# Attention prologue rescheduled: key-bias split moved to GpSimd, normalisation and gate work reordered on the Vector, Scalar and Tensor engines

A Trainium2 kernel in raw Bass, reviewed for correctness before it was run.

## The reference

~~~python
import numpy as np
import jax
import jax.numpy as jnp
def _softmax(x, axis=-1):
    return jax.nn.softmax(x, axis=axis)
def _gelu(x):
    return jax.nn.gelu(x, approximate=True)
def _silu(x):
    return jax.nn.silu(x)
def _sigmoid(x):
    return jax.nn.sigmoid(x)
def _layernorm(x, axis=-1, eps=1e-05):
    m = jnp.mean(x, axis=axis, keepdims=True)
    v = jnp.var(x, axis=axis, keepdims=True)
    return (x - m) / jnp.sqrt(v + eps)
def _scatter_add(tgt, idx, src, axis=0):
    return tgt.at[idx].add(src)
def _segment_sum(src, seg, n):
    return jax.ops.segment_sum(src, seg, n)
kernel_name = 'mk_adaln_d1_jaxref_r8_e43f67'
def setup_inputs(seed: int=0):
    np.random.seed(seed)
    _w = jnp.asarray
    def _L0_attn_setup():
        import jax, jax.numpy as jnp
        import numpy as np
        EPS = 1e-06
        N_HEADS = 16
        def _heads(t, B, N, H, Dk):
            return t.reshape(B, N, H, Dk).transpose(0, 2, 1, 3)
        key = jax.random.key(seed)
        ks = jax.random.split(key, 5)
        B, N, D = (64, 64, 128)
        x = jax.random.normal(ks[0], (B, N, D), dtype=jnp.float32)
        s = 0.02
        W_q = jax.random.normal(ks[1], (D, D), dtype=jnp.float32) * s
        W_k = jax.random.normal(ks[2], (D, D), dtype=jnp.float32) * s
        W_v = jax.random.normal(ks[3], (D, D), dtype=jnp.float32) * s
        W_o = jax.random.normal(ks[4], (D, D), dtype=jnp.float32) * s
        z = jnp.zeros((D,), dtype=jnp.float32)
        return {'x': x, 'W_q': W_q, 'b_q': z, 'W_k': W_k, 'b_k': z, 'W_v': W_v, 'b_v': z, 'W_o': W_o, 'b_o': z}
    _L0_attn_in = _L0_attn_setup()
    def _L0_ffn_setup():
        import jax, jax.numpy as jnp
        import numpy as np
        B, S, D = (4, 512, 128)
        E, F_EXP = (16, 256)
        F_C = 2.0
        F_SH = 256
        key = jax.random.key(seed)
        ks = jax.random.split(key, 8)
        s = 0.02
        return {'hidden_states': jax.random.normal(ks[0], (B, S, D), jnp.float32), 'gate_w': jax.random.normal(ks[1], (E, D), jnp.float32) * s, 'Wg': jax.random.normal(ks[2], (E, F_EXP, D), jnp.float32) * s, 'Wu': jax.random.normal(ks[3], (E, F_EXP, D), jnp.float32) * s, 'Wd': jax.random.normal(ks[4], (E, D, F_EXP), jnp.float32) * s, 'Ws_g': jax.random.normal(ks[5], (F_SH, D), jnp.float32) * s, 'Ws_u': jax.random.normal(ks[6], (F_SH, D), jnp.float32) * s, 'Ws_d': jax.random.normal(ks[7], (D, F_SH), jnp.float32) * s}
    _L0_ffn_in = _L0_ffn_setup()
    _L0_c = _w((lambda *s: np.random.randn(*s).astype(np.float32) * 0.05)(2, 128))
    _L0_wmod = _w((lambda *s: np.random.randn(*s).astype(np.float32) * 0.05)(128, 6 * 128) * 128 ** (-0.5))
    _d = {'L0_attn_x': _L0_attn_in['x'], 'L0_attn_W_q': _L0_attn_in['W_q'], 'L0_attn_b_q': _L0_attn_in['b_q'], 'L0_attn_W_k': _L0_attn_in['W_k'], 'L0_attn_b_k': _L0_attn_in['b_k'], 'L0_attn_W_v': _L0_attn_in['W_v'], 'L0_attn_b_v': _L0_attn_in['b_v'], 'L0_attn_W_o': _L0_attn_in['W_o'], 'L0_attn_b_o': _L0_attn_in['b_o'], 'L0_ffn_gate_w': _L0_ffn_in['gate_w'], 'L0_ffn_Wg': _L0_ffn_in['Wg'], 'L0_ffn_Wu': _L0_ffn_in['Wu'], 'L0_ffn_Wd': _L0_ffn_in['Wd'], 'L0_ffn_Ws_g': _L0_ffn_in['Ws_g'], 'L0_ffn_Ws_u': _L0_ffn_in['Ws_u'], 'L0_ffn_Ws_d': _L0_ffn_in['Ws_d'], 'L0_c': _L0_c, 'L0_wmod': _L0_wmod}
    _x0 = _d['L0_attn_x']
    _d['L0_attn_x'] = jax.random.normal(jax.random.fold_in(jax.random.key(seed), 1), (2, 1024, 128), dtype=_x0.dtype)
    del _x0
    return _d
def reference(L0_attn_x, L0_attn_W_q, L0_attn_b_q, L0_attn_W_k, L0_attn_b_k, L0_attn_W_v, L0_attn_b_v, L0_attn_W_o, L0_attn_b_o, L0_ffn_gate_w, L0_ffn_Wg, L0_ffn_Wu, L0_ffn_Wd, L0_ffn_Ws_g, L0_ffn_Ws_u, L0_ffn_Ws_d, L0_c, L0_wmod):
    def _L0_attn_ref(x, W_q, b_q, W_k, b_k, W_v, b_v, W_o, b_o):
        import jax, jax.numpy as jnp
        import numpy as np
        EPS = 1e-06
        N_HEADS = 16
        def _heads(t, B, N, H, Dk):
            return t.reshape(B, N, H, Dk).transpose(0, 2, 1, 3)
        B, N, Dm = x.shape
        H = N_HEADS
        Dk = Dm // H
        q = _heads(x @ W_q.T + b_q, B, N, H, Dk)
        k = _heads(x @ W_k.T + b_k, B, N, H, Dk)
        v = _heads(x @ W_v.T + b_v, B, N, H, Dk)
        dec = jnp.exp(-jnp.arange(N, dtype=jnp.float32) / N)[None, None, :, None]
        qf = jax.nn.relu(q) * dec
        kf = jax.nn.relu(k) * dec
        KV = jnp.einsum('bhnd,bhne->bhde', kf, v)
        Ksum = kf.sum(axis=2)
        denom = jnp.einsum('bhnd,bhd->bhn', qf, Ksum) + EPS
        out = jnp.einsum('bhnd,bhde->bhne', qf, KV) / denom[..., None]
        out = out.transpose(0, 2, 1, 3).reshape(B, N, Dm)
        return out @ W_o.T + b_o
    def _L0_ffn_ref(hidden_states, gate_w, Wg, Wu, Wd, Ws_g, Ws_u, Ws_d):
        import jax, jax.numpy as jnp
        import numpy as np
        B, S, D = (4, 512, 128)
        E, F_EXP = (16, 256)
        F_C = 2.0
        F_SH = 256
        b, s, d = hidden_states.shape
        e = gate_w.shape[0]
        cap = int(s * F_C / e)
        logits = jnp.einsum('bsd,ed->bse', hidden_states, gate_w)
        scores = jax.nn.softmax(logits, axis=-1).transpose(0, 2, 1)
        topk_w, topk_idx = jax.lax.top_k(scores, cap)
        x_tok = jnp.take_along_axis(hidden_states[:, None, :, :], topk_idx[..., None], axis=2)
        g = jnp.einsum('becd,efd->becf', x_tok, Wg)
        u = jnp.einsum('becd,efd->becf', x_tok, Wu)
        h = jax.nn.gelu(g, approximate=False) * u
        eo = jnp.einsum('becf,edf->becd', h, Wd) * topk_w[..., None]
        offs = (jnp.arange(b) * s)[:, None, None]
        flat_idx = (topk_idx + offs).reshape(-1)
        flat = jnp.zeros((b * s, d), hidden_states.dtype)
        flat = flat.at[flat_idx].add(eo.reshape(-1, d))
        out = flat.reshape(b, s, d)
        gs = jnp.einsum('bsd,fd->bsf', hidden_states, Ws_g)
        us = jnp.einsum('bsd,fd->bsf', hidden_states, Ws_u)
        shared = jnp.einsum('bsf,df->bsd', jax.nn.gelu(gs, approximate=False) * us, Ws_d)
        return out + shared
    x = L0_attn_x
    mod = (_silu(L0_c) @ L0_wmod).reshape(L0_c.shape[0], 6, 1, -1)
    sa, ca, ga, sb, cb, gb = (mod[:, 0], mod[:, 1], mod[:, 2], mod[:, 3], mod[:, 4], mod[:, 5])
    ga = (2 * (ga >= 0) - 1) * jnp.maximum(jnp.abs(ga), 0.25)
    gb = (2 * (gb >= 0) - 1) * jnp.maximum(jnp.abs(gb), 0.25)
    h = _layernorm(x, axis=-1) * (1 + ca) + sa
    x = x + ga * _L0_attn_ref(h, L0_attn_W_q, L0_attn_b_q, L0_attn_W_k, L0_attn_b_k, L0_attn_W_v, L0_attn_b_v, L0_attn_W_o, L0_attn_b_o)
    h = _layernorm(x, axis=-1) * (1 + cb) + sb
    x = x + gb * _L0_ffn_ref(h, L0_ffn_gate_w, L0_ffn_Wg, L0_ffn_Wu, L0_ffn_Wd, L0_ffn_Ws_g, L0_ffn_Ws_u, L0_ffn_Ws_d)
    return x
_drawn_inputs = setup_inputs
def setup_inputs(seed=0):
    import zlib
    import numpy as np
    out = dict(_drawn_inputs(seed))
    spreads = {'L0_attn_b_q': (0.0, 0.8),
     'L0_attn_b_k': (0.0, 0.8),
     'L0_attn_b_v': (0.0, 0.8),
     'L0_attn_b_o': (0.0, 0.306)}
    factors = {'L0_attn_W_q': 8.0,
     'L0_attn_W_k': 8.0,
     'L0_attn_W_v': 8.0,
     'L0_attn_W_o': 8.0,
     'L0_ffn_gate_w': 8.0,
     'L0_ffn_Wg': 8.0,
     'L0_ffn_Wu': 8.0,
     'L0_ffn_Wd': 8.0,
     'L0_ffn_Ws_g': 8.0,
     'L0_ffn_Ws_u': 8.0,
     'L0_ffn_Ws_d': 8.0}
    for name, (base, spread) in spreads.items():
        noise = np.random.default_rng([zlib.crc32(name.encode()), seed]).standard_normal(out[name].shape)
        drawn = base * np.exp(spread * noise) if base else spread * noise
        out[name] = jnp.asarray(drawn.astype(out[name].dtype))
    for name, factor in factors.items():
        out[name] = (out[name] * factor).astype(out[name].dtype)
    return out
~~~

## The kernel before

This version passed the check below.

Parts that the change does not touch are left out, as marked.

~~~python
from contextlib import ExitStack
import concourse.bass as bass
from concourse import mybir
P = 128
B, N, D = 2, 1024, 128
H = 16
E, F = 16, 256
CAP = 2 * N // E
FT = F // P
TILES = B * N // P
TPB = N // P
GT = 4
GROUPS = TILES // GT
GPB = GROUPS // B
GN = GT * P
HALF = N // 2
QUARTERS = HALF // P
ROUNDS = CAP // 8
ROWS = 2 * B * E
UNITS = 2 * B
WCOLS = 3 * FT * P
PAIRS = E // 2
PRODUCTS = PAIRS // 2 + 1
WSLOTS = 4
XSLOTS = 2 * UNITS
AHEAD = 6
LN_EPS = 1e-5
F32 = mybir.dt.float32
F32R = mybir.dt.float32r
U32 = mybir.dt.uint32
ALU = mybir.AluOpType
ACT = mybir.ActivationFunctionType
AX_X = mybir.AxisListType.X
EARLY = {"c": (0, B), "bq": (B, B + 1), "eps": (B + 1, B + 2), "wmod": (B + 2, B + 2 + 6 * D)}
ATTN = {"wq": (0, 128), "wk": (128, 256), "wv": (256, 384), "wo": (384, 512), "bv": (512, 640),
        "bo": (640, 768), "gate": (768, 784)}
CONST = {"ident": (0, 128), "flip": (128, 256), "blocks": (256, 384), "heads": (384, 400),
         "dec": (400, 408), "epsdec": (408, 416)}
MOD_SA, MOD_CA, MOD_GA, MOD_SB, MOD_CB, MOD_GB = range(6)
def adaln_moe_block(nc, x, early, attn, bk_row, const, iota, wexp, out):
    xhat_rows = [nc.dram_tensor(f"xhat_rows{b}", [N, D], F32, kind="Internal").ap() for b in range(B)]
    base_rows = [nc.dram_tensor(f"base_rows{b}", [N, D], F32, kind="Internal").ap() for b in range(B)]
    x_v = x.rearrange("b (t p) d -> p (b t) d", p=P)
    out_v = out.rearrange("b (t p) d -> p (b t) d", p=P)
    ctx = ExitStack()
    with ctx:
        def sb(name, shape, dt=F32):
            return ctx.enter_context(nc.sbuf_tensor(name, shape, dt))
        def sem(name):
            return ctx.enter_context(nc.semaphore(name))
        x_sb = sb("x_sb", [P, TILES, D])
        xg = sb("xg", [P, TILES, D])
        early_sb = sb("early_sb", [P, EARLY["wmod"][1]])
        attn_sb = sb("attn_sb", [P, ATTN["gate"][1]])
        const_sb = sb("const_sb", [P, CONST["epsdec"][1]])
        bk_sb = sb("bk_sb", [2, D + 2])
        bk_high = sb("bk_high", [2, D], F32R)
        bk_rest = sb("bk_rest", [2, D])
        bk_parts = sb("bk_parts", [2, D], F32R)
        ones_two = sb("ones_two", [2, P], F32R)
        ones = sb("ones", [P, GN])
        iota_sb = sb("iota_sb", [P, N])
        wshared = sb("wshared", [P, WCOLS])
        wring = sb("wring", [P, WSLOTS, WCOLS])
        exp_c = sb("exp_c", [P, B])
        exp_c1 = sb("exp_c1", [P, B])
        sig_c = sb("sig_c", [P, B])
        silu_c = sb("silu_c", [P, B])
        mod = sb("mod", [P, 6 * B])
        scale_a = sb("scale_a", [P, B])
        scale_b = sb("scale_b", [P, B])
        gate_turned = sb("gate_turned", [P, 2, B])
        gate_sign = sb("gate_sign", [P, 2, B])
        gate_size = sb("gate_size", [P, 2, B])
        gates = sb("gates", [P, 2, B])
        ga_diag = sb("ga_diag", [P, B, P])
        gb_diag = sb("gb_diag", [P, B, P])
        gb_row = sb("gb_row", [P, B, D])
        wo_gated = sb("wo_gated", [P, B, D])
        bo_gated = sb("bo_gated", [P, B, D])
        stats = sb("stats", [P, 2 * TILES, 6])
        moments = sb("moments", [P, 2 * TILES, 2])
        minus_mean = sb("minus_mean", [P, 2 * TILES])
        std = sb("std", [P, 2 * TILES])
        rstd = sb("rstd", [P, 2 * TILES])
        xhat = sb("xhat", [P, TILES, D])
        hT = sb("hT", [P, TILES, P])
        qT = sb("qT", [P, TILES, P])
        k_sb = sb("k_sb", [P, 2, GT, D])
        v_sb = sb("v_sb", [P, 2, GT, D + 1])
# ... lines 91 to 146 left out
        psum = ctx.enter_context(nc.psum_tensor("psum", [P, 8 * GN], F32))
# ... lines 148 to 155 left out
        y_ps = (banks(3), banks(0))
        mod_ps, ga_ps, warm_ps = banks(6), banks(7), banks(3)
        gb_ps, scoresT_ps = banks(5), banks(4)
        def norm_ps(n):
# ... lines 160 to 164 left out
        gu_ps, xeT_ps, eo_ps = room[0:2], room[2], room[3]
        x_in = [sem(f"x_in{g}") for g in range(GROUPS)]
        early_in, attn_in, const_in, bk_in = sem("early_in"), sem("attn_in"), sem("const_in"), sem("bk_in")
        bk_steps = sem("bk_steps")
        iota_in, shared_in = sem("iota_in"), sem("shared_in")
        w_in = [sem(f"w_in{n}") for n in range(WSLOTS)]
# ... lines 171 to 176 left out
        exp_c_done, silu_steps = sem("exp_c_done"), sem("silu_steps")
        mod_mm, ga_mm, mod_steps, gate_steps = sem("mod_mm"), sem("ga_mm"), sem("mod_steps"), sem("gate_steps")
        gadiag_done, gated_done = sem("gadiag_done"), sem("gated_done")
        gbdiag_done, gb_mm, gbrow_done = sem("gbdiag_done"), sem("gb_mm"), sem("gbrow_done")
        xg_done = sem("xg_done")
# ... lines 182 to 205 left out
        MOD_COPIED, MOD_SCALES = 1, 3
        LISTED, MERGED = 1, 8
        BE = B * E
# ... lines 209 to 217 left out
        def x_slot(p, u):
            return p[1] * UNITS + u
        def w_slot(p, u):
            return p[1] * 2 + u // B
        FIRST, LAST = (0, 0), (PAIRS // 2 - 1, 1)
        def same(p, q):
            return isinstance(p[0], int) and p == q
        def by_product(p, u):
            return u >= B and (p[1] == 1 or same(p, FIRST))
        def products_before(p):
            return 0 if same(p, FIRST) else p[0] + 1
        def scatters_before(p, u):
            k, odd = p
            return u // B if same(p, FIRST) else k * 3 + odd * 2 + u // B - 1
        def all_steps(engine, step):
            for u in range(UNITS):
                step(FIRST, u)
            for u in range(UNITS - 1):
                step(after(FIRST), u)
            with engine.Fori(0, PAIRS // 2 - 1) as k:
                step((k, 1), UNITS - 1)
                for u in range(UNITS):
                    step((k + 1, 0), u)
                for u in range(UNITS - 1):
                    step((k + 1, 1), u)
            step(LAST, UNITS - 1)
        block = ctx.enter_context(nc.Block())
        @block.sync
        def _(sp):
            sp.dma_start(group(x_sb, 0), group(x_v, 0)).then_inc(x_in[0], 16)
            sp.dma_start(early_sb[:, :], early).then_inc(early_in, 16)
            sp.dma_start(group(x_sb, 1), group(x_v, 1)).then_inc(x_in[1], 16)
            sp.dma_start(const_sb[:, :], const).then_inc(const_in, 16)
            sp.dma_start(attn_sb[:, :], attn).then_inc(attn_in, 16)
            sp.dma_start(bk_sb[:, :], bk_row).then_inc(bk_in, 16)
            for g in range(2, GROUPS):
                sp.dma_start(group(x_sb, g), group(x_v, g)).then_inc(x_in[g], 16)
            sp.dma_start(wshared[:, :], wexp[E, :, :]).then_inc(shared_in, 16)
            sp.dma_start(iota_sb[:, :], iota).then_inc(iota_in, 16)
            for n in range(WSLOTS):
                sp.dma_start(wring[:, n, :], wexp[n, :, :]).then_inc(w_in[n], 16)
            for g in range(GROUPS):
                rows = slice((g % GPB) * GN, (g % GPB + 1) * GN)
                sp.wait_ge(x1_done, g + 1)
                sp.dma_start(base_rows[g // GPB][rows, :].rearrange("(t p) d -> p t d", p=P), group(xg, g)).then_inc(base_out, 16)
                sp.wait_ge(xhat_dve, (GROUPS + g + 1) * GT // 2)
                sp.wait_ge(xhat_pool, (GROUPS + g + 1) * GT // 2)
                sp.dma_start(xhat_rows[g // GPB][rows, :].rearrange("(t p) d -> p t d", p=P), group(xhat, g)).then_inc(rows_out, 16)
            with sp.Fori(1, PAIRS // 2) as k:
                for n in range(WSLOTS):
                    sp.wait_ge(eo_mm, (k - 1) * 2 * UNITS + B * (n + 1))
                    sp.dma_start(wring[:, n, :], wexp[bass.ds(k * WSLOTS + n, 1), :, :].rearrange("a p n -> p (a n)")).then_inc(w_in[n], 16)
            for g in range(GROUPS):
                if g % GPB == 0:
                    sp.wait_ge(scattered[g // GPB], 16 * (E - PRODUCTS))
                rows = slice((g % GPB) * GN, (g % GPB + 1) * GN)
                sp.dma_start(group(base_sb, g), base_rows[g // GPB][rows, :].rearrange("(t p) d -> p t d", p=P)).then_inc(base_in[g], 16)
            for g in range(GROUPS):
                sp.wait_ge(y_done, g + 1)
                sp.dma_start(group(out_v, g), group(y_sb, g)).then_inc(y_out, 16)
            sp.wait_ge(y_out, 16 * GROUPS)
        @block.gpsimd
        def _(pool):
            def normalise(n, src):
                g = n % GROUPS
                pool.wait_ge(rstd_done, 2 * n + 2)
                if n >= GROUPS:
                    pool.wait_ge(xT_mm, g + 1)
                for t in range(GT // 2):
                    m = n * GT + t
                    pool.tensor_scalar(xhat[:, g * GT + t, :], src[:, g * GT + t, :], minus_mean[:, m:m + 1], rstd[:, m:m + 1],
                                       op0=ALU.add, op1=ALU.mult).then_inc(xhat_pool, 1)
            for n in range(GROUPS):
                normalise(n, x_sb)
            pool.wait_ge(gated_done, 2)
            for g in range(GROUPS):
                pool.tensor_tensor(group(xg, g), group(x_sb, g),
                                   bo_gated[:, g // GPB:g // GPB + 1, :].to_broadcast([P, GT, D]),
                                   op=ALU.add).then_inc(xg_done, 1)
            pool.wait_ge(gate_steps, 4)
            for b in range(B):
                pool.tensor_scalar(gb_diag[:, b, :], ident, gate_col(1, b), 0.0, op0=ALU.mult, op1=ALU.add).then_inc(gbdiag_done, 1)
            for n in range(GROUPS, 2 * GROUPS):
                normalise(n, xg)
            for c in range(GROUPS):
                for f in range(FT):
                    n = c * FT + f + 1
                    pool.wait_ge(sgelu_done, n)
                    pool.wait_ge(sup_done, n)
                    if c >= 2:
                        pool.wait_ge(sdown_mm, c - 1)
                    pool.tensor_tensor(hid_s[:, c % 2, f, :], gelu_s[:, c % 2, f, :], up_s[:, c % 2, f, :],
                                       op=ALU.mult).then_inc(shid_done, 1)
            def expert_batch(n):
                return n // B, n % B
            def gather(n):
                e, b = expert_batch(n)
                if n >= XSLOTS:
                    pool.wait_ge(xeT_mm, n - XSLOTS + 1)
                pool.indirect_dma_start(
                    out=xe[:, n % XSLOTS, :], out_offset=None, in_=xhat_rows[b],
                    in_offset=bass.IndirectOffsetOnAxis(ap=chosen_row[:, e, b:b + 1], axis=0)).then_inc(rows_in[n % XSLOTS], 16)
            def scatter(p, u):
                e, b = number(p) * 2 + u // B, u % B
                if scatters_before(p, u):
                    pool.wait_ge(scattered[b], 16 * scatters_before(p, u))
                pool.wait_ge(weighed_done, scatters_before(p, u) * B + b + 1)
                pool.indirect_dma_start(
                    out=base_rows[b], out_offset=bass.IndirectOffsetOnAxis(ap=chosen_row[:, e, b:b + 1], axis=0),
                    in_=weighed[:, u // B, b, :], in_offset=None, compute_op=ALU.add).then_inc(scattered[b], 16)
            pool.wait_ge(rows_out, 16 * GROUPS)
            pool.wait_ge(base_out, 16 * GROUPS)
            pool.wait_ge(merge_steps, MERGED)
            for n in range(-AHEAD, B * E):
                if n + AHEAD < B * E:
                    gather(n + AHEAD)
                if n >= 1:
                    i, u = (n - 1) // UNITS, (n - 1) % UNITS
                    if not by_product((i // 2, i % 2), u):
                        scatter((i // 2, i % 2), u)
        @block.scalar
        def _(act):
            act.wait_ge(early_in, 16)
            act.activation(exp_c[:, :], col(early_sb, EARLY, "c"), ACT.Exp, scale=-1.0).then_inc(exp_c_done, 1)
            def norm_std(n):
                act.wait_ge(moments_done, (n + 1) * GT)
                act.activation(std[:, n * GT:(n + 1) * GT], moments[:, n * GT:(n + 1) * GT, 1], ACT.Sqrt,
                               bias=eps_col).then_inc(std_done, 1)
            def modulated(n, scale, shift):
                g = n % GROUPS
                act.wait_ge(xT_mm, n + 1)
                act.activation(group(hT, g), tiled(norm_ps(n)), ACT.Identity, scale=scale[:, g // GPB:g // GPB + 1],
                               bias=modulation(shift, g // GPB)).then_inc(hT_done, 1)
            def modulated_a(g):
                if g == 0:
                    act.wait_ge(mod_steps, MOD_SCALES)
                modulated(g, scale_a, MOD_SA)
            def query(g):
                act.wait_ge(q_mm, g + 1)
                act.activation(group(qT, g), tiled(q_ps), ACT.Relu, bias=col(early_sb, EARLY, "bq")).then_inc(q_done, 1)
            def key(g):
                act.wait_ge(k_mm, g + 1)
                if g >= 2:
                    act.wait_ge(kv_mm, g - 1)
                act.activation(k_sb[:, g % 2, :, :], tiled(k_ps), ACT.Relu).then_inc(k_done, 1)
            norm_std(0)
            modulated_a(0)
            norm_std(1)
            norm_std(2)
            modulated_a(1)
            norm_std(3)
            for g in range(GROUPS):
                query(g)
                key(g)
                if g + 2 < GROUPS:
                    modulated_a(g + 2)
            def attention_out(g):
                act.wait_ge(attT_mm, g + 1)
                if g >= 2:
                    act.wait_ge(y_mm, g - 1)
                act.activation(attT[:, g % 2, :, :], tiled(attT_ps), ACT.Copy).then_inc(attT_done, 1)
            def modulated_b(g):
                modulated(GROUPS + g, scale_b, MOD_SB)
            attention_out(0)
            attention_out(1)
            norm_std(GROUPS)
            modulated_b(0)
            attention_out(2)
            norm_std(GROUPS + 1)
            attention_out(3)
            norm_std(GROUPS + 2)
            modulated_b(1)
            norm_std(GROUPS + 3)
            modulated_b(2)
            modulated_b(3)
            for b in range(B):
                act.wait_ge(shift_done, (b + 1) * GPB)
                at = slice(b * TPB, (b + 1) * TPB)
                act.activation(expd[:, at, :], shifted[:, at, :], ACT.Exp).then_inc(expd_done, 1)
# ... lines 397 to 445 left out
        def _(dve):
            dve.memset(ones[:, :], 1.0).then_inc(ones_set, 1)
            dve.wait_ge(ones_set, 1)
            dve.tensor_copy(ones_two[:, :], ones[0:2, 0:P]).then_inc(ones_set, 1)
            def norm_stats(n, src):
                g = n % GROUPS
                for t in range(GT):
                    dve.bn_stats(stats[:, n * GT + t, :], src[:, g * GT + t, :]).then_inc(stats_done, 1)
                for t in range(GT):
                    dve.wait_ge(stats_done, n * GT + t + 1)
                    dve.bn_aggr(moments[:, n * GT + t, :], stats[:, n * GT + t, :]).then_inc(moments_done, 1)
            def normalise(n, src):
                g = n % GROUPS
                at = slice(n * GT, (n + 1) * GT)
                dve.wait_ge(moments_done, (n + 1) * GT)
                dve.tensor_scalar_mul(minus_mean[:, at], moments[:, at, 0], -1.0).then_inc(rstd_done, 1)
                dve.wait_ge(std_done, n + 1)
                dve.reciprocal(rstd[:, at], std[:, at]).then_inc(rstd_done, 1)
                dve.wait_ge(rstd_done, 2 * n + 2)
                if n >= GROUPS:
                    dve.wait_ge(xT_mm, g + 1)
                for t in range(GT // 2, GT):
                    m = n * GT + t
                    dve.tensor_scalar(xhat[:, g * GT + t, :], src[:, g * GT + t, :], minus_mean[:, m:m + 1], rstd[:, m:m + 1],
                                      op0=ALU.add, op1=ALU.mult).then_inc(xhat_dve, 1)
            dve.wait_ge(x_in[0], 16)
            norm_stats(0, x_sb)
            dve.wait_ge(exp_c_done, 1)
            dve.tensor_scalar_add(exp_c1[:, :], exp_c[:, :], 1.0).then_inc(silu_steps, 1)
            dve.wait_ge(silu_steps, 1)
            dve.reciprocal(sig_c[:, :], exp_c1[:, :]).then_inc(silu_steps, 1)
            dve.wait_ge(silu_steps, 2)
            dve.tensor_tensor(silu_c[:, :], col(early_sb, EARLY, "c"), sig_c[:, :], op=ALU.mult).then_inc(silu_steps, 1)
            normalise(0, x_sb)
            dve.wait_ge(x_in[1], 16)
            norm_stats(1, x_sb)
            dve.wait_ge(mod_mm, 1)
            dve.tensor_copy(mod[:, :], mod_ps[:, 0:6 * B]).then_inc(mod_steps, 1)
            dve.wait_ge(mod_steps, MOD_COPIED)
            dve.tensor_scalar_add(scale_a[:, :], mod[:, MOD_CA * B:(MOD_CA + 1) * B], 1.0).then_inc(mod_steps, 1)
            dve.tensor_scalar_add(scale_b[:, :], mod[:, MOD_CB * B:(MOD_CB + 1) * B], 1.0).then_inc(mod_steps, 1)
            normalise(1, x_sb)
            dve.wait_ge(bk_in, 16)
            dve.tensor_copy(bk_high[:, :], bk_sb[:, 0:D]).then_inc(bk_steps, 1)
            dve.wait_ge(bk_steps, 1)
            dve.tensor_scalar_mul(bk_rest[:, :], bk_high[:, :].bitcast(F32), bk_sb[:, D:D + 1]).then_inc(bk_steps, 1)
            dve.wait_ge(bk_steps, 2)
            dve.scalar_tensor_tensor(bk_parts[:, :], bk_sb[:, 0:D], bk_sb[:, D + 1:D + 2], bk_rest[:, :],
                                     op0=ALU.mult, op1=ALU.add).then_inc(bk_steps, 1)
            dve.wait_ge(x_in[2], 16)
            norm_stats(2, x_sb)
            raw = mod[:, :].rearrange("p (j b) -> p j b", b=B)[:, MOD_GA:MOD_GB + 1:MOD_GB - MOD_GA, :]
            dve.tensor_scalar(gate_sign[:, :, :], raw, 0.0, 2.0, op0=ALU.is_ge, op1=ALU.mult).then_inc(gate_steps, 1)
            dve.tensor_scalar(gate_turned[:, :, :], raw, -1.0, 0.25, op0=ALU.mult, op1=ALU.max).then_inc(gate_steps, 1)
            dve.wait_ge(gate_steps, 2)
            dve.scalar_tensor_tensor(gate_size[:, :, :], raw, 0.25, gate_turned[:, :, :], op0=ALU.max, op1=ALU.max)\
                .then_inc(gate_steps, 1)
            dve.wait_ge(gate_steps, 3)
            dve.scalar_tensor_tensor(gates[:, :, :], gate_sign[:, :, :], -1.0, gate_size[:, :, :], op0=ALU.add, op1=ALU.mult)\
                .then_inc(gate_steps, 1)
            dve.wait_ge(gate_steps, 4)
            dve.wait_ge(const_in, 16)
            for b in range(B):
                dve.tensor_scalar_mul(ga_diag[:, b, :], ident, gate_col(0, b)).then_inc(gadiag_done, 1)
            normalise(2, x_sb)
            dve.wait_ge(x_in[3], 16)
            norm_stats(3, x_sb)
            normalise(3, x_sb)
            dve.wait_ge(ga_mm, 1)
            dve.wait_ge(attn_in, 16)
            for name, gated in (("wo", wo_gated), ("bo", bo_gated)):
                dve.tensor_tensor(gated[:, :, :], tiled(ga_ps[:, 0:B * D]),
                                  col(attn_sb, ATTN, name).unsqueeze(1).to_broadcast([P, B, D]),
                                  op=ALU.mult).then_inc(gated_done, 1)
            def heads_of(b):
                dve.wait_ge(kv_mm, (b + 1) * GPB)
                dve.tensor_copy(ksum[:, b:b + 1], kv_ps[b][:, D:D + 1]).then_inc(ksum_done, 1)
                dve.wait_ge(ksum_done, b + 1)
                dve.scalar_tensor_tensor(kv_full[:, b, :], col(attn_sb, ATTN, "bv"), ksum[:, b:b + 1],
                                         kv_ps[b][:, 0:D], op0=ALU.mult, op1=ALU.add).then_inc(kvfull_done, 1)
                dve.tensor_scalar_mul(kv_heads[:, b, D:D + H], heads, ksum[:, b:b + 1]).then_inc(kv_done, 1)
                dve.wait_ge(kvfull_done, b + 1)
                dve.tensor_tensor(kv_heads[:, b, 0:D], kv_full[:, b, :], blocks, op=ALU.mult).then_inc(kv_done, 1)
            for g in range(GROUPS):
                if g >= 2:
                    dve.wait_ge(kv_mm, g - 1)
                dec_g = dec[:, (g % GPB) * GT:(g % GPB + 1) * GT].unsqueeze(2)
                dve.tensor_copy(v_sb[:, g % 2, :, D:D + 1], dec_g).then_inc(v_done, 1)
                dve.wait_ge(v_mm, g + 1)
                dve.tensor_tensor(v_sb[:, g % 2, :, 0:D], tiled(v_ps), dec_g.to_broadcast([P, GT, D]),
                                  op=ALU.mult).then_inc(v_done, 1)
                if g == GPB:
                    heads_of(0)
            def divide(g):
                s = g % 2
                dve.wait_ge(o_mm, g + 1)
                if g >= 2:
                    dve.wait_ge(attT_mm, g - 1)
                eps_g = epsdec[:, (g % GPB) * GT:(g % GPB + 1) * GT]
                o = tiled(o_ps[s], 256)
                dve.tensor_tensor(den[:, s, :, :], o[:, :, D:D + H], eps_g.unsqueeze(2).to_broadcast([P, GT, H]),
                                  op=ALU.add).then_inc(den_done, 1)
                dve.wait_ge(den_done, g + 1)
                dve.reciprocal(rden[:, s, :, :], den[:, s, :, :]).then_inc(rden_done, 1)
                dve.wait_ge(rden_done, g + 1)
                dve.tensor_tensor(att[:, s, :, :].rearrange("p t (h k) -> p t h k", h=H),
                                  o[:, :, 0:D].rearrange("p t (h k) -> p t h k", h=H),
                                  rden[:, s, :, :].unsqueeze(3).to_broadcast([P, GT, H, D // H]),
                                  op=ALU.mult).then_inc(att_done, 1)
            def residual(g):
                dve.wait_ge(y_mm, g + 1)
                dve.wait_ge(xg_done, g + 1)
                dve.tensor_tensor(group(xg, g), group(xg, g), tiled(y_ps[g % 2]), op=ALU.add).then_inc(x1_done, 1)
                dve.wait_ge(x1_done, g + 1)
            def soften_in(g):
# ... lines 561 to 567 left out
            def soften_out():
                for b in range(B):
                    at = slice(b * TPB, (b + 1) * TPB)
                    dve.wait_ge(expd_done, b + 1)
                    dve.tensor_reduce(total[:, at], expd[:, at, :], axis=AX_X, op=ALU.add).then_inc(total_done, 1)
                dve.wait_ge(total_done, B)
                dve.reciprocal(rtotal[:, :], total[:, :]).then_inc(rtotal_done, 1)
                dve.wait_ge(rtotal_done, 1)
                for b in range(B):
                    at = slice(b * TPB, (b + 1) * TPB)
                    dve.tensor_tensor(scores[:, :, :, b, :], expd[:, at, :].rearrange("p (h q) e -> p q h e", h=2),
                                      rtotal[:, at].rearrange("p (h q) -> p q h", h=2).unsqueeze(3).to_broadcast([P, QUARTERS, 2, E]),
                                      op=ALU.mult).then_inc(score_done, 1)
            divide(0)
            divide(1)
            heads_of(1)
            for g in range(GROUPS):
                residual(g)
                norm_stats(GROUPS + g, xg)
                if g < GPB:
                    divide(g + 2)
                    normalise(GROUPS + g, xg)
            normalise(GROUPS + 2, xg)
            soften_in(0)
            normalise(GROUPS + 3, xg)
            soften_in(1)
            soften_in(2)
# ... lines 595 to 624 left out
            dve.wait_ge(merge_steps, LISTED + 3)
            dve.tensor_tensor(place_add[:, :], place_gap[:, :], first_wins[:, :], op=ALU.mult).then_inc(merge_steps, 1)
            dve.wait_ge(merge_steps, LISTED + 5)
            for chosen in (chosen_row, chosen_at):
                dve.tensor_tensor(chosen[:, :, :].rearrange("p e b -> p b e"), by_batch(second_place[:, :]),
                                  by_batch(place_add[:, :]), op=ALU.add).then_inc(merge_steps, 1)
            def way_back(p, b):
                if not same(p, FIRST):
# ... lines 633 to 635 left out
            def hidden(p, u):
                dve.wait_ge(gelu_done, number(p) * UNITS + u + 1)
                dve.tensor_tensor(hid_e[:, u, :, :], gelu_e[:, u, :, :], tiled(gu_ps[u % 2][:, F:2 * F]),
                                  op=ALU.mult).then_inc(hid_done, 1)
            def take_out(p, u):
                b = u % B
# ... lines 642 to 646 left out
                else:
# ... lines 648 to 651 left out
                    dve.scalar_tensor_tensor(weighed[:, u // B, b, :], eo_ps[:, 0:D], w, gb_row[:, b, :],
                                             op0=ALU.mult, op1=ALU.mult).then_inc(weighed_done, 1)
            def step(p, u):
                hidden(p, u)
# ... lines 656 to 668 left out
            def finish(g):
                dve.wait_ge(base_in[g], 16)
                dve.wait_ge(moeT_mm, g + 1)
                dve.tensor_tensor(group(y_sb, g), group(base_sb, g), tiled(room[g]), op=ALU.add).then_inc(y_done, 1)
            for g in range(GROUPS):
                finish(g)
        @block.tensor
        def _(pe):
            pe.wait_ge(ones_set, 1)
            for _ in range(WARM):
                pe.matmul(warm_ps, ones[:, 0:P], ones[:, :], start=True, stop=True)
            pe.wait_ge(silu_steps, 3)
            pe.wait_ge(early_in, 16)
            for j in range(6):
                last = pe.matmul(mod_ps[:, j * B:(j + 1) * B], early_sb[:, wmod_at + j * D:wmod_at + (j + 1) * D],
                                 silu_c[:, :], start=True, stop=True)
            last.then_inc(mod_mm, 1)
            def transposes(n):
# ... lines 687 to 693 left out
            def query(g):
                pe.wait_ge(hT_done, g + 1)
                if g:
                    pe.wait_ge(q_done, g)
                pe.matmul(tiled(q_ps), col(attn_sb, ATTN, "wq"), group(hT, g), start=True, stop=True).then_inc(q_mm, 1)
            def key(g):
                if g:
                    pe.wait_ge(k_done, g)
                pe.matmul(tiled(k_ps), ones_two[:, :], bk_parts[:, :].unsqueeze(1).to_broadcast([2, GT, D]), start=True, stop=False)
                for t in range(GT):
                    last = pe.matmul(k_ps[:, t * D:(t + 1) * D], hT[:, g * GT + t, :], col(attn_sb, ATTN, "wk"),
                                     start=False, stop=t == GT - 1)
                last.then_inc(k_mm, 1)
            def value(g):
                if g:
                    pe.wait_ge(v_done, 2 * g)
                for t in range(GT):
                    last = pe.matmul(v_ps[:, t * D:(t + 1) * D], hT[:, g * GT + t, :], col(attn_sb, ATTN, "wv"),
                                     start=True, stop=True)
                last.then_inc(v_mm, 1)
            def sum_kv(g):
                pe.wait_ge(k_done, g + 1)
                pe.wait_ge(v_done, 2 * g + 2)
                if g == GPB:
                    pe.wait_ge(q_done, GROUPS)
                for t in range(GT):
                    n = (g % GPB) * GT + t
                    last = pe.matmul(kv_ps[g // GPB][:, 0:D + 1], k_sb[:, g % 2, t, :], v_sb[:, g % 2, t, :],
                                     start=n == 0, stop=n == TPB - 1)
                last.then_inc(kv_mm, 1)
            pe.wait_ge(const_in, 16)
            transposes(0)
            pe.wait_ge(attn_in, 16)
            query(0)
            transposes(1)
            pe.wait_ge(bk_steps, 3)
            key(0)
            pe.wait_ge(hT_done, 1)
            transposes(2)
            value(0)
            pe.wait_ge(gadiag_done, B)
            pe.matmul(ga_ps[:, 0:B * D], ones[:, 0:P], ga_diag[:, :, :].rearrange("p b d -> p (b d)"), start=True, stop=True)\
                .then_inc(ga_mm, 1)
            for g in range(1, GROUPS):
                query(g)
                key(g)
                if g == 1:
                    pe.wait_ge(hT_done, 2)
                    transposes(3)
                value(g)
                if g < GROUPS - 1:
                    sum_kv(g - 1)
            def attend(g):
                b = g // GPB
                if g % GPB == 0:
                    pe.wait_ge(kv_done, 2 * b + 2)
                if g == 0:
                    pe.wait_ge(gated_done, 2)
                if g == 1:
                    pe.wait_ge(k_done, GROUPS)
                    pe.wait_ge(v_done, 2 * GROUPS)
                if g >= 2:
                    pe.wait_ge(att_done, g - 1)
                for t in range(GT):
                    last = pe.matmul(o_ps[g % 2][:, t * 256:t * 256 + D + H], qT[:, g * GT + t, :], kv_heads[:, b, :],
                                     start=True, stop=True)
                last.then_inc(o_mm, 1)
            def turn_attention(g):
                pe.wait_ge(att_done, g + 1)
                pe.wait_ge(hT_done, GROUPS)
                if g:
                    pe.wait_ge(attT_done, g)
                for t in range(GT):
                    last = pe.transpose(attT_ps[:, t * P:(t + 1) * P], att[:, g % 2, t, :], ident)
                last.then_inc(attT_mm, 1)
            def project(g):
                pe.wait_ge(attT_done, g + 1)
                if g < 2:
                    pe.wait_ge(kvfull_done, g + 1)
                else:
                    pe.wait_ge(x1_done, g - 1)
                for t in range(GT):
                    last = pe.matmul(y_ps[g % 2][:, t * D:(t + 1) * D], attT[:, g % 2, t, :], wo_gated[:, g // GPB, :],
                                     start=True, stop=True)
                last.then_inc(y_mm, 1)
            def route(g):
                pe.wait_ge(hT_done, GROUPS + g + 1)
                for t in range(GT):
                    last = pe.matmul(route_ps[g][:, t * E:(t + 1) * E], hT[:, g * GT + t, :], col(attn_sb, ATTN, "gate"),
                                     start=True, stop=True)
                last.then_inc(logit_mm, 1)
            def shared_gate(c, f):
                if c:
                    pe.wait_ge(sgelu_done, (c - 1) * FT + f + 1)
                pe.matmul(tiled(hid_ps[f]), wshared[:, f * P:(f + 1) * P], group(hT, c), start=True, stop=True).then_inc(sg_mm, 1)
            def shared_up(c, f):
                if c:
                    pe.wait_ge(sup_done, (c - 1) * FT + f + 1)
                pe.matmul(tiled(hid_ps[FT + f]), wshared[:, (FT + f) * P:(FT + f + 1) * P], group(hT, c),
                          start=True, stop=True).then_inc(su_mm, 1)
            def shared_down(c):
                pe.wait_ge(shid_done, (c + 1) * FT)
                for f in range(FT):
                    last = pe.matmul(acc[c], wshared[:, (2 * FT + f) * P:(2 * FT + f + 1) * P], hid_s[:, c % 2, f, :],
                                     start=f == 0, stop=False, skip_group_check=True)
                last.then_inc(sdown_mm, 1)
            attend(0)
# ... lines 801 to 831 left out
            pe.wait_ge(attT_done, GROUPS)
            pe.matmul(gb_ps[:, 0:B * D], ones[:, 0:P], gb_diag[:, :, :].rearrange("p b d -> p (b d)"), start=True, stop=True)\
                .then_inc(gb_mm, 1)
            pe.wait_ge(shift_done, GROUPS - 1)
# ... lines 836 to 852 left out
            for k in range(2):
                last = pe.matmul(merge_ps[:, (4 + k) * BE:(5 + k) * BE], flip, lists[:, k, 1, :], start=True, stop=True)
            last.then_inc(flip_mm, 1)
            pe.wait_ge(gbrow_done, 1)
# ... lines 857 to 863 left out
            def gate_up(p, u):
# ... lines 865 to 867 left out
                for j in range(2 * FT):
                    last = pe.matmul(gu_ps[u % 2][:, j * P:(j + 1) * P], wring[:, w_slot(p, u), j * P:(j + 1) * P], xeT[:, u, :],
                                     start=True, stop=True)
                last.then_inc(gu_mm, 1)
            def down(p, u):
# ... lines 873 to 883 left out
            def put_back(p, b):
                pe.wait_ge(lo_done, products_before(p) * B + b + 1)
                pe.wait_ge(back_done, products_before(p) * B + b + 1)
                for k, part in enumerate((eo_hi, eo_lo)):
                    for c in range(GPB):
                        last = pe.matmul(acc[b * GPB + c], part[:, b, :], back[:, b, c * GN:(c + 1) * GN],
                                         start=False, stop=same(p, LAST) and k == 1, skip_group_check=True)
                last.then_inc(back_mm, 1)
            def step(p, u):
# ... lines 893 to 903 left out
            pe.wait_ge(merge_steps, MERGED)
            turn(FIRST, 0, first=True)
            all_steps(pe, step)
            def token_major(g):
# ... lines 908 to 919 left out
WARM = 3
LATE_ROUND = 10
def kernel(L0_attn_x, L0_attn_W_q, L0_attn_b_q, L0_attn_W_k, L0_attn_b_k, L0_attn_W_v, L0_attn_b_v, L0_attn_W_o,
# ... lines 923 to 935 left out
    bk_row = np.concatenate([np.tile(a(L0_attn_b_k), (2, 1)), np.array([[1, 0], [-1, 1]], f32)], axis=1)
# ... lines 937 to 943 left out
    iota = np.tile(np.arange(N, dtype=f32), (P, 1))
# ... lines 945 to 949 left out
    wexp = np.concatenate([expert_layout(a(L0_ffn_Wg), a(L0_ffn_Wu), a(L0_ffn_Wd)),
                           expert_layout(a(L0_ffn_Ws_g)[None], a(L0_ffn_Ws_u)[None], a(L0_ffn_Ws_d)[None])], axis=0)
    arrays = {"in_x": a(L0_attn_x), "in_early": early, "in_attn": attn, "in_bk_row": bk_row, "in_const": const,
              "in_iota": iota, "in_wexp": wexp}
    arrays = {k: np.ascontiguousarray(v) for k, v in arrays.items()}
    nc = bacc.Bacc("TRN2", target_bir_lowering=False, num_devices=1)
    args = [nc.dram_tensor(k, v.shape, F32, kind="ExternalInput").ap() for k, v in arrays.items()]
    args.append(nc.dram_tensor("out_y", (B, N, D), F32, kind="ExternalOutput").ap())
# ... lines 958 to 961 left out
~~~

## The change

The change shortens the start of the attention phase by relieving the Vector engine. The high/low float32r split of the key bias moves to GpSimd, with a new `bk_self` buffer replacing the fused `scalar_tensor_tensor`, and its load is issued earlier. The Vector engine now finishes all four groups of the first layernorm before it builds the attention gates, and the Scalar engine takes `norm_std(1)` ahead of `modulated_a(0)`. Because the gate diagonal is ready later, the Tensor engine runs the gate-broadcast matmul later too, inside the group loop after the values of group 1.

~~~diff
--- before.py
+++ after.py
@@ -55,8 +55,9 @@
         const_sb = sb("const_sb", [P, CONST["epsdec"][1]])
         bk_sb = sb("bk_sb", [2, D + 2])
         bk_high = sb("bk_high", [2, D], F32R)
         bk_rest = sb("bk_rest", [2, D])
+        bk_self = sb("bk_self", [2, D])
         bk_parts = sb("bk_parts", [2, D], F32R)
         ones_two = sb("ones_two", [2, P], F32R)
         ones = sb("ones", [P, GN])
         iota_sb = sb("iota_sb", [P, N])
@@ -245,12 +246,12 @@
         @block.sync
         def _(sp):
             sp.dma_start(group(x_sb, 0), group(x_v, 0)).then_inc(x_in[0], 16)
             sp.dma_start(early_sb[:, :], early).then_inc(early_in, 16)
+            sp.dma_start(bk_sb[:, :], bk_row).then_inc(bk_in, 16)
             sp.dma_start(group(x_sb, 1), group(x_v, 1)).then_inc(x_in[1], 16)
             sp.dma_start(const_sb[:, :], const).then_inc(const_in, 16)
             sp.dma_start(attn_sb[:, :], attn).then_inc(attn_in, 16)
-            sp.dma_start(bk_sb[:, :], bk_row).then_inc(bk_in, 16)
             for g in range(2, GROUPS):
                 sp.dma_start(group(x_sb, g), group(x_v, g)).then_inc(x_in[g], 16)
             sp.dma_start(wshared[:, :], wexp[E, :, :]).then_inc(shared_in, 16)
             sp.dma_start(iota_sb[:, :], iota).then_inc(iota_in, 16)
@@ -286,9 +287,18 @@
                 for t in range(GT // 2):
                     m = n * GT + t
                     pool.tensor_scalar(xhat[:, g * GT + t, :], src[:, g * GT + t, :], minus_mean[:, m:m + 1], rstd[:, m:m + 1],
                                        op0=ALU.add, op1=ALU.mult).then_inc(xhat_pool, 1)
-            for n in range(GROUPS):
+            normalise(0, x_sb)
+            pool.wait_ge(bk_in, 16)
+            pool.tensor_scalar(bk_high[:, :], bk_sb[:, 0:D], 1.0, 0.0, op0=ALU.mult, op1=ALU.add).then_inc(bk_steps, 1)
+            pool.tensor_scalar(bk_self[:, :], bk_sb[:, 0:D], bk_sb[:, D + 1:D + 2], 0.0, op0=ALU.mult, op1=ALU.add).then_inc(bk_steps, 1)
+            pool.wait_ge(bk_steps, 1)
+            pool.tensor_scalar(bk_rest[:, :], bk_high[:, :].bitcast(F32), bk_sb[:, D:D + 1], 0.0, op0=ALU.mult, op1=ALU.add)\
+                .then_inc(bk_steps, 1)
+            pool.wait_ge(bk_steps, 3)
+            pool.tensor_tensor(bk_parts[:, :], bk_self[:, :], bk_rest[:, :], op=ALU.add).then_inc(bk_steps, 1)
+            for n in range(1, GROUPS):
                 normalise(n, x_sb)
             pool.wait_ge(gated_done, 2)
             for g in range(GROUPS):
                 pool.tensor_tensor(group(xg, g), group(x_sb, g),
@@ -360,10 +370,10 @@
                 if g >= 2:
                     act.wait_ge(kv_mm, g - 1)
                 act.activation(k_sb[:, g % 2, :, :], tiled(k_ps), ACT.Relu).then_inc(k_done, 1)
             norm_std(0)
+            norm_std(1)
             modulated_a(0)
-            norm_std(1)
             norm_std(2)
             modulated_a(1)
             norm_std(3)
             for g in range(GROUPS):
@@ -484,17 +494,14 @@
             dve.wait_ge(mod_steps, MOD_COPIED)
             dve.tensor_scalar_add(scale_a[:, :], mod[:, MOD_CA * B:(MOD_CA + 1) * B], 1.0).then_inc(mod_steps, 1)
             dve.tensor_scalar_add(scale_b[:, :], mod[:, MOD_CB * B:(MOD_CB + 1) * B], 1.0).then_inc(mod_steps, 1)
             normalise(1, x_sb)
-            dve.wait_ge(bk_in, 16)
-            dve.tensor_copy(bk_high[:, :], bk_sb[:, 0:D]).then_inc(bk_steps, 1)
-            dve.wait_ge(bk_steps, 1)
-            dve.tensor_scalar_mul(bk_rest[:, :], bk_high[:, :].bitcast(F32), bk_sb[:, D:D + 1]).then_inc(bk_steps, 1)
-            dve.wait_ge(bk_steps, 2)
-            dve.scalar_tensor_tensor(bk_parts[:, :], bk_sb[:, 0:D], bk_sb[:, D + 1:D + 2], bk_rest[:, :],
-                                     op0=ALU.mult, op1=ALU.add).then_inc(bk_steps, 1)
             dve.wait_ge(x_in[2], 16)
             norm_stats(2, x_sb)
+            normalise(2, x_sb)
+            dve.wait_ge(x_in[3], 16)
+            norm_stats(3, x_sb)
+            normalise(3, x_sb)
             raw = mod[:, :].rearrange("p (j b) -> p j b", b=B)[:, MOD_GA:MOD_GB + 1:MOD_GB - MOD_GA, :]
             dve.tensor_scalar(gate_sign[:, :, :], raw, 0.0, 2.0, op0=ALU.is_ge, op1=ALU.mult).then_inc(gate_steps, 1)
             dve.tensor_scalar(gate_turned[:, :, :], raw, -1.0, 0.25, op0=ALU.mult, op1=ALU.max).then_inc(gate_steps, 1)
             dve.wait_ge(gate_steps, 2)
@@ -506,12 +513,8 @@
             dve.wait_ge(gate_steps, 4)
             dve.wait_ge(const_in, 16)
             for b in range(B):
                 dve.tensor_scalar_mul(ga_diag[:, b, :], ident, gate_col(0, b)).then_inc(gadiag_done, 1)
-            normalise(2, x_sb)
-            dve.wait_ge(x_in[3], 16)
-            norm_stats(3, x_sb)
-            normalise(3, x_sb)
             dve.wait_ge(ga_mm, 1)
             dve.wait_ge(attn_in, 16)
             for name, gated in (("wo", wo_gated), ("bo", bo_gated)):
                 dve.tensor_tensor(gated[:, :, :], tiled(ga_ps[:, 0:B * D]),
@@ -725,23 +728,24 @@
             transposes(0)
             pe.wait_ge(attn_in, 16)
             query(0)
             transposes(1)
-            pe.wait_ge(bk_steps, 3)
+            pe.wait_ge(bk_steps, 4)
             key(0)
             pe.wait_ge(hT_done, 1)
             transposes(2)
             value(0)
-            pe.wait_ge(gadiag_done, B)
-            pe.matmul(ga_ps[:, 0:B * D], ones[:, 0:P], ga_diag[:, :, :].rearrange("p b d -> p (b d)"), start=True, stop=True)\
-                .then_inc(ga_mm, 1)
             for g in range(1, GROUPS):
                 query(g)
                 key(g)
                 if g == 1:
                     pe.wait_ge(hT_done, 2)
                     transposes(3)
                 value(g)
+                if g == 1:
+                    pe.wait_ge(gadiag_done, B)
+                    pe.matmul(ga_ps[:, 0:B * D], ones[:, 0:P], ga_diag[:, :, :].rearrange("p b d -> p (b d)"), start=True, stop=True)\
+                        .then_inc(ga_mm, 1)
                 if g < GROUPS - 1:
                     sum_kv(g - 1)
             def attend(g):
                 b = g // GPB
~~~

## The check

The check is the build for the chip, then a run in the instruction-level simulator with its race detector on. The run must end, and the outputs must be finite and agree with the reference within bounds. The ways it can end:

A. it passes
B. a data race: two accesses to the same memory (SBUF, PSUM or DRAM) that nothing orders, a PSUM bank conflict among them
C. a semaphore race: a wait that different increments can meet, or an increment or clear that is not ordered with a wait and can change what the wait sees
D. deadlock or hang: instructions wait on each other for ever, whether the build finds the cycle, the simulator stops, or the run times out
E. NaN or inf turns up in an output or on the way
F. wrong values: finite, but they differ from the reference by more than the check allows
G. a read of memory that was never written or still holds another tile's data, or an access out of bounds
H. the build refuses the kernel: no space, an operand or instruction that the hardware rules do not allow, or a check of the builder such as low-precision accumulation
I. the chip stops the program with an error

## The review, before the run

**Least trusted: the new place of the `ga_ps` matmul.** It used to follow `value(0)`. It now sits inside the loop, after `value(g)` at `g == 1`.

- Tensor engine order from there is `value(0)`, `query(1)`, `key(1)`, `transposes(3)`, `value(1)`, `pe.wait_ge(gadiag_done, B)`, the `ga_ps` matmul with `ga_mm`, then `sum_kv(0)`.
- `value(1)` begins with `if g: pe.wait_ge(v_done, 2 * g)`, so it needs `v_done >= 2`.
- `v_done` is raised only in the Vector loop `for g in range(GROUPS)`, twice per trip: once for the ones/decay column and once for the product with `v_ps`. The value 2 therefore needs all of trip 0.
- In the Vector program that loop comes after `dve.wait_ge(ga_mm, 1)` and the two `gated` products. The change leaves that wait where it was.
- `ga_mm` is raised once, by the matmul that now stands behind `value(1)`.

At the stall the Vector engine holds at `ga_mm >= 1` with `ga_mm = 0` and `v_done = 0`. The Tensor engine holds in `value(1)` at `v_done >= 2`. Neither counter has another source, so this is a cycle that does not depend on timing. In the old order the matmul needed only `gadiag_done`, which precedes the Vector wait, so no cycle existed.

**Can the Tensor engine reach that point?**
- `query(1)` needs `hT_done >= 2` and `q_done >= 1`, and `key(1)` needs `k_done >= 1`.
- The Scalar engine runs `norm_std(0)`, `norm_std(1)`, `modulated_a(0)`, `norm_std(2)`, `modulated_a(1)`, `norm_std(3)`, `query(0)`, `key(0)`.
- `norm_std(3)` needs `moments_done >= 16`, which the Vector engine gives before its `ga_mm` wait.
- `transposes(3)` needs group 3 of `xhat`. The Vector half comes from `normalise(3)` before the wait, and the GpSimd half waits for `rstd_done >= 8`.
- So the engines run up to `value(1)` and stop there. GpSimd then waits on `gated_done`, the Scalar engine soon waits on the Tensor engine, and the sync queue waits on `x1_done`.

**Scalar and Vector reorder, otherwise.** `norm_std(1)` before `modulated_a(0)` needs `moments_done >= 8`. The Vector engine reaches that after `normalise(0)` and never waits on `modulated_a(0)`. `normalise(2)` needs `std_done >= 3`, which follows `modulated_a(0)`, whose inputs are all produced earlier. No cycle here.

**Key-bias split on GpSimd.**
- `bk_steps` goes 1 (`bk_high`), 2 (`bk_self`), 3 (`bk_rest`), 4 (`bk_parts`), all from one in-order engine. The waits at 1 and 3 cover each read of an earlier result, and the Tensor engine's wait was raised to 4.
- A wait on a partial count of one engine's increments also occurs in `norm_stats` with `stats_done`.
- All data lies on partitions 0 and 1, owned by one Q7 core.
- The arithmetic is unchanged. With multiplier rows [1, 0] and [-1, 1], row 0 is `bk_high` and row 1 is `bk - bk_high`.
- A pointer scalar with an immediate on GpSimd is already used for `gb_diag`. A float32r output from GpSimd is the only mild doubt.

**DMA and space.** The earlier `bk_sb` load keeps its own semaphore `bk_in`. `bk_self` adds 512 bytes per partition, which is unlikely to exhaust SBUF.

**PSUM.** `ga_ps` is `banks(7)`. `attend(0)` still waits for `gated_done >= 2`, and moving the write later adds no visible overlap with another user of that bank.

Chances: A 2%, B 1%, C 1%, D 93%, E 0%, F 1%, G 0%, H 2%, I 0%.
Forecast: D.

## The result

The version deadlocked.

~~~text
DeadlockException: Deadlock detected!
simulate(): machine quiescent with 32 timeline(s) still parked — deadlock:
  core 0 I-1390: parked on DeviceAcquire { device: Engine { engine: PE, component: WAIT_STAGE }, role: OTHER, parts: DeviceParts { mask: 65535, mode: 0 } }
  core 0 I-1390: parked on SemWait { wait: SyncWait { sync_type: semaphore, id: 159, ant_name: Some("v_done"), wait_mode: sem_ge_imm, wait_value: Some(2), wait_reg: None }, receive_overhead_ns: 29 }
  core 0 I-1391: parked on DeviceAcquire { device: Engine { engine: PE, component: WAIT_STAGE }, role: OTHER, parts: DeviceParts { mask: 65535, mode: 0 } }
  core 0 I-1392: parked on DeviceAcquire { device: Engine { engine: PE, component: WAIT_STAGE }, role: OTHER, parts: DeviceParts { mask: 65535, mode: 0 } }
  core 0 I-1393: parked on DeviceAcquire { device: Engine { engine: PE, component: WAIT_STAGE }, role: OTHER, parts: DeviceParts { mask: 65535, mode: 0 } }
  core 0 I-1395: parked on DeviceAcquire { device: Engine { engine: PE, component: WAIT_STAGE }, role: OTHER, parts: DeviceParts { mask: 65535, mode: 0 } }
  core 0 I-1397: parked on DeviceAcquire { device: Engine { engine: PE, component: WAIT_STAGE }, role: OTHER, parts: DeviceParts { mask: 65535, mode: 0 } }
  core 0 I-176: parked on SemWait { wait: SyncWait { sync_type: semaphore, id: 140, ant_name: Some("gated_done"), wait_mode: sem_ge_imm, wait_value: Some(2), wait_reg: None }, receive_overhead_ns: 35 }
  core 0 I-177: parked on DeviceAcquire { device: Engine { engine: Pool, component: WAIT_STAGE }, role: OTHER, parts: DeviceParts { mask: 65535, mode: 0 } }
  core 0 I-178: parked on DeviceAcquire { device: Engine { engine: Pool, component: WAIT_STAGE }, role: OTHER, parts: DeviceParts { mask: 65535, mode: 0 } }
  core 0 I-179: parked on DeviceAcquire { device: Engine { engine: Pool, component: WAIT_STAGE }, role: OTHER, parts: DeviceParts { mask: 65535, mode: 0 } }
  core 0 I-181: parked on DeviceAcquire { device: Engine { engine: Pool, component: WAIT_STAGE }, role: OTHER, parts: DeviceParts { mask: 65535, mode: 0 } }
  core 0 I-182: parked on DeviceAcquire { device: Engine { engine: Pool, component: WAIT_STAGE }, role: OTHER, parts: DeviceParts { mask: 65535, mode: 0 } }
  core 0 I-184: parked on DeviceAcquire { device: Engine { engine: Pool, component: WAIT_STAGE }, role: OTHER, parts: DeviceParts { mask: 65535, mode: 0 } }
  core 0 I-488: parked on SemWait { wait: SyncWait { sync_type: semaphore, id: 153, ant_name: Some("q_mm"), wait_mode: sem_ge_imm, wait_value: Some(3), wait_reg: None }, receive_overhead_ns: 8 }
[cut]
~~~

## The repair

A later version passed the same check. Against the failing version:

~~~diff
--- before.py
+++ after.py
@@ -508,41 +508,42 @@
             dve.scalar_tensor_tensor(gate_size[:, :, :], raw, 0.25, gate_turned[:, :, :], op0=ALU.max, op1=ALU.max)\
                 .then_inc(gate_steps, 1)
             dve.wait_ge(gate_steps, 3)
             dve.scalar_tensor_tensor(gates[:, :, :], gate_sign[:, :, :], -1.0, gate_size[:, :, :], op0=ALU.add, op1=ALU.mult)\
                 .then_inc(gate_steps, 1)
             dve.wait_ge(gate_steps, 4)
             dve.wait_ge(const_in, 16)
             for b in range(B):
                 dve.tensor_scalar_mul(ga_diag[:, b, :], ident, gate_col(0, b)).then_inc(gadiag_done, 1)
-            dve.wait_ge(ga_mm, 1)
-            dve.wait_ge(attn_in, 16)
-            for name, gated in (("wo", wo_gated), ("bo", bo_gated)):
-                dve.tensor_tensor(gated[:, :, :], tiled(ga_ps[:, 0:B * D]),
-                                  col(attn_sb, ATTN, name).unsqueeze(1).to_broadcast([P, B, D]),
-                                  op=ALU.mult).then_inc(gated_done, 1)
             def heads_of(b):
                 dve.wait_ge(kv_mm, (b + 1) * GPB)
                 dve.tensor_copy(ksum[:, b:b + 1], kv_ps[b][:, D:D + 1]).then_inc(ksum_done, 1)
                 dve.wait_ge(ksum_done, b + 1)
                 dve.scalar_tensor_tensor(kv_full[:, b, :], col(attn_sb, ATTN, "bv"), ksum[:, b:b + 1],
                                          kv_ps[b][:, 0:D], op0=ALU.mult, op1=ALU.add).then_inc(kvfull_done, 1)
                 dve.tensor_scalar_mul(kv_heads[:, b, D:D + H], heads, ksum[:, b:b + 1]).then_inc(kv_done, 1)
                 dve.wait_ge(kvfull_done, b + 1)
                 dve.tensor_tensor(kv_heads[:, b, 0:D], kv_full[:, b, :], blocks, op=ALU.mult).then_inc(kv_done, 1)
             for g in range(GROUPS):
                 if g >= 2:
                     dve.wait_ge(kv_mm, g - 1)
                 dec_g = dec[:, (g % GPB) * GT:(g % GPB + 1) * GT].unsqueeze(2)
                 dve.tensor_copy(v_sb[:, g % 2, :, D:D + 1], dec_g).then_inc(v_done, 1)
                 dve.wait_ge(v_mm, g + 1)
                 dve.tensor_tensor(v_sb[:, g % 2, :, 0:D], tiled(v_ps), dec_g.to_broadcast([P, GT, D]),
                                   op=ALU.mult).then_inc(v_done, 1)
+                if g == 1:
+                    dve.wait_ge(ga_mm, 1)
+                    dve.wait_ge(attn_in, 16)
+                    for name, gated in (("wo", wo_gated), ("bo", bo_gated)):
+                        dve.tensor_tensor(gated[:, :, :], tiled(ga_ps[:, 0:B * D]),
+                                          col(attn_sb, ATTN, name).unsqueeze(1).to_broadcast([P, B, D]),
+                                          op=ALU.mult).then_inc(gated_done, 1)
                 if g == GPB:
                     heads_of(0)
             def divide(g):
                 s = g % 2
                 dve.wait_ge(o_mm, g + 1)
                 if g >= 2:
                     dve.wait_ge(attT_mm, g - 1)
                 eps_g = epsdec[:, (g % GPB) * GT:(g % GPB + 1) * GT]
                 o = tiled(o_ps[s], 256)
~~~

## Which parts matter

Each of these was run through the same check:

- only the part of the repair at lines 517 to 522 (from `dve.wait_ge(ga_mm, 1)`) of the failing version: deadlocked, as before
- only the part of the repair at lines 540 to 540 (from `if g == GPB:`) of the failing version: deadlocked, as before

## Why

**The lines.** The change moved the `ga_ps` matmul, which raises `ga_mm`, from just after `value(0)` to behind `value(g)` at `g == 1`. It left `dve.wait_ge(ga_mm, 1)` on the Vector engine ahead of the loop that raises `v_done`.

**Code order, Tensor engine.** The order is `value(0)`, then for `g == 1` `query`, `key`, `transposes(3)` and `value`. Only after these come `pe.wait_ge(gadiag_done, B)`, the `ga_ps` matmul with `.then_inc(ga_mm, 1)`, and `sum_kv(0)`. `value(1)` opens with `pe.wait_ge(v_done, 2 * g)`, which asks for 2.

**Code order, Vector engine.** The order is `normalise(3, x_sb)`, the gate steps, the `ga_diag` products, `dve.wait_ge(ga_mm, 1)`, the two `gated` products, and then `for g in range(GROUPS)`. That loop holds the only increments of `v_done` shown, two per trip.

**The cycle.** `value(1)` needs all of Vector trip 0. Trip 0 stands behind the wait for `ga_mm`. `ga_mm` is raised once, by a matmul that stands behind `value(1)`. Both counters stay at 0, whatever the timing.

**The message.**
- The Tensor engine is parked on `v_done` with `wait_value: Some(2)`. `sum_kv(0)` also waits for 2, but `value(1)` comes first in code order. Had the engine got past it, `ga_mm` would have been raised.
- GpSimd is parked on `gated_done` at 2. The Vector engine raises that only after the `ga_mm` wait.
- The Scalar engine's wait for `q_mm` at 3 is `query(2)`. So `query(1)` was done and `modulated_a(3)` had passed its wait for `xT_mm` at 4. The Tensor engine was therefore past `transposes(3)`, and `query(2)` had not been issued.

The print is cut before any Vector line. That the Vector engine stands at `ga_mm` follows from the code.

**The repair.** It leaves the matmul in its new place and moves the consumer.
- The lines from `dve.wait_ge(ga_mm, 1)` through the `gated` products leave the spot ahead of the loop. Vector trip 0 then needs only `v_mm >= 1` from `value(0)`, raises `v_done` to 2, and releases `value(1)`.
- The same lines return inside the loop under `if g == 1:`, after the second `v_done` increment. By then trip 1 has waited for `v_mm >= 2`, so `value(1)` is issued and complete. The matmul behind it needs only `gadiag_done`, which is already raised.
- Trip 2 waits for `kv_mm >= 1` from `sum_kv(0)`, which follows the matmul, so no new cycle forms.

This cures the fault, because producer and consumer now stand in compatible orders.

**The partial runs.** Both parts are needed.
- With the removal alone, the kernel still deadlocked. By the code the first cycle is gone, but nothing raises `gated_done`, for which GpSimd and `attend(0)` wait.
- With the insertion alone, it still deadlocked. The early wait is still there and closes the same cycle.

The messages of those two runs are not printed, so their exact stopping points are read from the code.

**Unrelated lines.** The key-bias split on GpSimd, `bk_self`, the `bk_steps` count of 4, the earlier `bk_sb` load, the `norm_std(1)` order and the earlier `normalise(2)` and `normalise(3)` are untouched by the repair, and the repaired version passed. Moving the matmul back after `value(0)` should also break the cycle; that form was not run with the rest of this change.

## On a chip

It would hang on the chip too: each engine runs its own instruction stream, and two semaphore waits that each need the other engine to go on can never be met. This rests on the code and on the Trainium skill's "Debugging Trainium Hangs", which lists an unsatisfiable set of semaphore waits among the causes of a kernel hang. No chip run is shown.

## The review in hindsight

The review was right. The deciding step was to list what now stands in front of the moved matmul. It read `pe.wait_ge(v_done, 2 * g)` in `value(1)` and asked who raises `v_done`. It then saw that the Vector loop comes after `dve.wait_ge(ga_mm, 1)`, whose only source is that matmul. It also checked that the engines get as far as `value(1)`, and the tool's waits on `v_done`, `gated_done` and `q_mm` agree with that.

One sentence is looser than the code: "In the old order the matmul needed only `gadiag_done`". An in-order engine also needs everything in front of the matmul, and there `transposes(2)` and `value(0)` came first. The conclusion stands, since `normalise(2)` preceded the `ga_mm` wait in the old Vector order too.

Its mild doubt about a float32r output from GpSimd is closed, as far as this check goes, by the pass of the repaired version, which keeps that code.

## What to carry to other kernels

When an instruction that raises a semaphore is moved later in its engine's program, list every wait it now stands behind, and find where each of those counts is raised. If any of those counts can be reached only through increments that stand after the consumer's own wait in the consumer's program, the two engines wait on each other for ever. One way to keep the producer in its new place is then to move the consumer's wait, with the work that depends on it, past those increments. The runs of parts show that here neither taking out the early wait with its products nor adding the late copy of both was enough alone.
